# A change to a kernel

A Trainium2 kernel in Tile for eight cores. Each change is traced through the code before it is run; then its result is given, and at the end why.

## The inputs

From the reference program:

~~~python
kernel_name = 'mk_adj_resnorm_d1_adj_r2_4fba0b'
_drawn_inputs = setup_float32
def setup_float32(seed: int=0):
    np.random.seed(seed)
    _w = jnp.asarray
    def _rec_inputs():
        import jax
        import jax.numpy as jnp
        _gk = jax.random.key(0)
        x = -0.001547 + 1.001 * jax.random.normal(jax.random.fold_in(_gk, 1), (2048, 64), jnp.float32)
        _w = (1.0 + jnp.arange(2048, dtype=jnp.float32)) ** (-0.5)
        _w = _w / _w.mean()
        _pij = jnp.clip(0.000976562 * _w[:, None] * _w[None, :], 0.0, 1.0)
        _a = jax.random.uniform(jax.random.fold_in(_gk, 2), (2048, 2048)) < _pij
        _a = jnp.logical_or(_a, jnp.eye(2048, dtype=bool))
        _af = _a.astype(jnp.float32)
        _af = _af * jax.random.uniform(jax.random.fold_in(_gk, 3), (2048, 2048), jnp.float32, 0.05, 1)
        adj = _af
        return (x, adj)
    x, adj = _rec_inputs()
    def _L0_gnn_setup():
        import jax, jax.numpy as jnp
        import numpy as np
        def _laplacian(A):
            d = jnp.sum(A, axis=-1)
            dinv = 1.0 / jnp.sqrt(d)
            return A * dinv[:, None] * dinv[None, :]
        def _poly(A, theta):
            t = jax.nn.sigmoid(theta)
            N = A.shape[-1]
            P = jnp.eye(N, dtype=A.dtype)
            seg = P
            for i in range(theta.shape[0]):
                seg = seg @ A
                P = P + seg * t[i]
            return P
        key = jax.random.key(0)
        k1, k2, k3, k4 = jax.random.split(key, 4)
        N, DIN, DOUT, K_CHEB = (2048, 64, 64, 2)
        return {'x': jax.random.normal(k1, (N, DIN), dtype=jnp.float32), 'A': jax.random.uniform(k2, (N, N), dtype=jnp.float32), 'theta': jax.random.normal(k3, (K_CHEB,), dtype=jnp.float32), 'W': jax.random.normal(k4, (DOUT, DIN), dtype=jnp.float32) / np.float32(np.sqrt(DIN)), 'b': jnp.zeros((DOUT,), dtype=jnp.float32), 'k': 4}
    _L0_gnn_all = _L0_gnn_setup()
    _L0_gnn_in = {k: v for k, v in _L0_gnn_all.items() if k in ('theta', 'W', 'b')}
    del _L0_gnn_all
    return {'x': x, 'adj': adj, 'L0_gnn_theta': _L0_gnn_in['theta'], 'L0_gnn_W': _L0_gnn_in['W'], 'L0_gnn_b': _L0_gnn_in['b']}
def setup_float32(seed=0):
    import zlib
    import numpy as np
    out = dict(_drawn_inputs(seed))
    spreads = {'L0_gnn_b': (0.0, 0.1)}
    factors = {'L0_gnn_theta': 64.0}
    for name, (base, spread) in spreads.items():
        noise = np.random.default_rng([zlib.crc32(name.encode()), seed]).standard_normal(out[name].shape)
        drawn = base * np.exp(spread * noise) if base else spread * noise
        out[name] = jnp.asarray(drawn.astype(out[name].dtype))
    for name, factor in factors.items():
        out[name] = (out[name] * factor).astype(out[name].dtype)
    return out
def setup_inputs():
    return {k: jnp.asarray(v).astype(jnp.bfloat16) for k, v in setup_float32(0).items()}
~~~

## The kernel

This version passes the check below.

~~~python
import concourse.bass as bass
from concourse import mybir
from concourse.masks import make_identity
F32 = mybir.dt.float32
BF = mybir.dt.bfloat16
U32 = mybir.dt.uint32
I32 = mybir.dt.int32
ALU = mybir.AluOpType
ACTF = mybir.ActivationFunctionType
N, P, KT, D = 2048, 128, 16, 64
DEPTH = 3
def input_shard_spec():
    return {}
def kernel(tc, ins, outs):
    nc = tc.nc
    x, adj = ins["x"], ins["adj"]
    theta, W, b = ins["L0_gnn_theta"], ins["L0_gnn_W"], ins["L0_gnn_b"]
    out = outs[0]
    groups = [list(range(8))]
    pid = nc.partition_id()
    own = pid * 256
    with (
        tc.sbuf_pool(name="sb", bufs=1) as sb,
        tc.psum_pool(name="ps", bufs=1) as ps,
        tc.tile_pool(name="dr", bufs=1, space=bass.MemoryType.DRAM) as dr,
        tc.manual_schedule(engines={mybir.EngineType.PE, mybir.EngineType.DVE, mybir.EngineType.Activation, mybir.EngineType.SP}),
    ):
        def after(dep, on):
            tc.add_manual_dep(
                dep.ins,
                on.ins.name,
                mybir.DependencyInfo(mybir.DependencyClass.Sync, mybir.DependencyReason.DATA),
                reason="bounded load queue",
            )
        aown = sb.tile([P, 2, N], BF, name="aown")
        A = [[sb.tile([P, 4, 512], BF, name=f"A{n}_{g}") for g in range(4)] for n in range(4)]
        av = adj.rearrange("(g k p) c -> g p k c", g=4, p=P)
        def loadA(n, g, eng=None):
            return (eng or nc.sync).dma_start(out=A[n][g][:], in_=av[g][:, :, n * 512 : (n + 1) * 512])
        nc.scalar.preload_act_table(ACTF.Sigmoid)
        th = sb.tile([P, 2], BF, name="th")
        nc.scalar.dma_start(out=th[:], in_=theta[:].unsqueeze(0).broadcast_to([P, 2]))
        OWN = [(0, 512), (512, 512), (1024, 512), (1536, 256), (1792, 256)]
        for c0, w in OWN:
            nc.sync.dma_start(
                out=aown[:, :, c0 : c0 + w],
                in_=adj[bass.ds(own, 256), c0 : c0 + w].rearrange("(t p) c -> p t c", p=P),
            )
        wz = sb.tile([P, 512], BF, name="wz")
        nc.vector.memset(wz[:], 0.0)
        wbd = sb.tile([P, 2, D], BF, name="wbd")
        nc.vector.memset(wbd[:], 0.0)
        for h in range(2):
            nc.sync.dma_start(out=wbd[h * D : (h + 1) * D, h, :], in_=W[:, :])
        xa = sb.tile([P, KT, D], BF, name="xa")
        nc.sync.dma_start(
            out=xa[:, 0:12, :].rearrange("p (g k) d -> p g k d", k=4), in_=x[0:1536, :].rearrange("(g p k) d -> p g k d", p=P, k=4)
        )
        nc.sync.dma_start(out=xa[:, 12:16, :], in_=x[1536:N, :].rearrange("(k p) d -> p k d", p=P))
        loadA(0, 0)
        warm = ps.tile([P, 512], F32, name="warm", tag="tr", bufs=2)
        for _ in range(7):
            nc.tensor.matmul(warm[:], wz[:, :P], wz[:], start=True, stop=True)
        ident = sb.tile([P, P], BF, name="ident")
        make_identity(nc, ident[:])
        ones = sb.tile([P, 1], BF, name="ones")
        nc.vector.memset(ones[:], 1.0)
        rev = sb.tile([P, N], I32, name="rev")
        nc.gpsimd.iota(rev[:], pattern=[[-1, N]], base=N - 1, channel_multiplier=0)
        fac = sb.tile([P, 512], F32, name="fac")
        nc.gpsimd.tensor_scalar(
            fac[:], rev[:, 1536:], 2.0**-22, 1.0 - 2.0**-12 - 511 * 2.0**-22, op0=ALU.mult, op1=ALU.add
        )
        t01 = sb.tile([P, 2], F32, name="t01")
        nc.scalar.activation(t01[:], th[:], ACTF.Sigmoid)
        nc.scalar.preload_act_table(ACTF.Sqrt)
        onec = sb.tile([P, 1], F32, name="onec")
        nc.vector.memset(onec[:], 1.0)
        epsc = sb.tile([P, 1], F32, name="epsc")
        nc.vector.memset(epsc[:], 1e-5)
        def rsqrt(dst, src, nm, cols, bias=0.0):
            r = sb.tile([P, cols], F32, name=nm + "_sq")
            nc.scalar.activation(r[:], src, ACTF.Sqrt, bias=bias)
            nc.vector.reciprocal(dst, r[:])
        def hilo(src, cols, nm):
            hl = sb.tile([P, cols, 2], BF, name=nm)
            nc.vector.tensor_copy(hl[:, :, 0], src)
            nc.vector.tensor_sub(hl[:, :, 1], src, hl[:, :, 0])
            return hl
        dall = sb.tile([P, 8, 2], F32, name="dall")
        gall = sb.tile([P, 8, 2], F32, name="gall")
        crow = sb.tile([P, 8, 256], F32, name="crow")
        oall = [sb.tile([P, 8, D], BF, name=f"oall{t}") for t in range(2)]
        with (
            tc.collective(
                replica_groups=groups,
                shared_outs=[dall[:], gall[:], crow[:], oall[0][:], oall[1][:]],
                sems=5,
            ) as cc,
        ):
            AT = [sb.tile([P, 4, 256], BF, name=f"AT{q}") for q in range(4)]
            at = lambda k, t: AT[k // 4][:, k % 4, t * P : (t + 1) * P]
            pd = ps.tile([P, 2], F32, name="pd", tag="sp")
            def dmm(k0, k1):
                for t in range(2):
                    for k in range(k0, k1):
                        nc.tensor.matmul(
                            pd[:, t : t + 1], at(k, t), ones[:], start=(k == 0 and t == 0), stop=(k == KT - 1), skip_group_check=True
                        )
            pend = []
            for c0, w in OWN:
                k0, k1 = c0 // P, (c0 + w) // P
                for t in range(2):
                    pt = ps.tile([P, 4, P], BF, name=f"pt{k0}{t}", tag="acc", bufs=5)
                    for k in range(k0, k1):
                        nc.tensor.transpose(pt[:, k - k0, :], aown[:, t, k * P : (k + 1) * P], ident[:])
                    dst = AT[k0 // 4][:, k0 % 4 : k0 % 4 + k1 - k0, t * P : (t + 1) * P]
                    if t == 0:
                        nc.scalar.copy(dst, pt[:, : k1 - k0, :])
                    else:
                        nc.vector.tensor_copy(dst, pt[:, : k1 - k0, :])
                pend.append((k0, k1))
                if len(pend) == 2 and k1 < 13:
                    dmm(*pend.pop(0))
            for pr in pend:
                dmm(*pr)
            down = sb.tile([P, 2], F32, name="down")
            idown = nc.vector.tensor_copy(down[:], pd[:])
            cc.remote_dma_broadcast_einops(dall[:], down[:], remote_sem=cc.sems[0], repeat="R p c -> S p R c")
            cc.wait_inc(cc.sems[0], 16, acquire=[dall[:]])
            dv = dall[:].rearrange("p r t -> p (r t)")
            i01 = loadA(0, 1)
            after(i01, idown)
            chain = [i01, loadA(0, 2)]
            brow = sb.tile([P, D], BF, name="brow")
            nc.sync.dma_start(out=brow[:], in_=b[:].unsqueeze(0).broadcast_to([P, D]))
            xown = sb.tile([P, 2, D], BF, name="xown")
            nc.sync.dma_start(out=xown[:], in_=x[bass.ds(own, 256), :].rearrange("(t p) d -> p t d", p=P))
            rdo = sb.tile([P, 2], F32, name="rdo")
            nc.vector.reciprocal(rdo[:], down[:])
            dinvo = sb.tile([P, 2], F32, name="dinvo")
            rsqrt(dinvo[:], down[:], "dinvo", 2)
            zd = dr.tile([1536, D], BF, name="zd")
            wT = sb.tile([P, P], BF, name="wT")
            zs = sb.tile([P, 12, D], BF, name="zs")
            zb = sb.tile([P, 4, D], BF, name="zb")
            xT = [sb.tile([P, 4, P], BF, name=f"xT{h}") for h in range(2)]
            wbf = wbd[:].rearrange("p h d -> p (h d)")
            pwT = ps.tile([P, P], BF, name="pwT", tag="sp")
            nc.tensor.transpose(pwT[:], wbf, ident[:])
            nc.vector.tensor_copy(wT[:], pwT[:])
            for h in range(2):
                pxT = ps.tile([P, 4, P], BF, name=f"pxT{h}", tag="tr", bufs=2)
                for kk in range(4):
                    k = h * 8 + kk * 2
                    nc.tensor.transpose(pxT[:, kk, :], xa[:, k : k + 2, :].rearrange("p k d -> p (k d)"), ident[:])
                if h == 0:
                    nc.vector.tensor_copy(xT[h][:], pxT[:])
                else:
                    nc.scalar.copy(xT[h][:], pxT[:])
            def zpart(h):
                pz = ps.tile([P, 8, D], F32, name=f"pz{h}", tag="tr", bufs=2)
                for kk in range(4):
                    nc.tensor.matmul(pz[:, kk * 2 : kk * 2 + 2, :], xT[h][:, kk, :], wT[:], start=True, stop=True)
                if h == 0:
                    nc.scalar.copy(zs[:, 0:8, :], pz[:])
                else:
                    nc.scalar.copy(zs[:, 8:12, :], pz[:, 0:4, :])
                    nc.scalar.copy(zb[:], pz[:, 4:8, :])
            rd = sb.tile([P, KT], F32, name="rd")
            dinv = sb.tile([P, KT], F32, name="dinv")
            ATs = [sb.tile([P, 256], BF, name=f"ATs{k}") for k in range(KT)]
            def scale(k0, k1):
                for k in range(k0, k1):
                    nc.vector.tensor_scalar(ATs[k][:], AT[k // 4][:, k % 4, :], rd[:, k : k + 1], t01[:, 1:2], op0=ALU.mult, op1=ALU.mult)
            nc.vector.reciprocal(rd[:], dv)
            scale(0, 1)
            rsqrt(dinv[:], dv, "dinv", KT)
            dinvhl = hilo(dinv[:], KT, "dinvhl")
            scale(1, 5)
            T = [sb.tile([P, N], F32, name=f"T{t}") for t in range(2)]
            def T_act(t):
                nc.scalar.activation(T[t][:], aown[:, t, :], ACTF.Copy, scale=t01[:, 0:1])
            def T_diag(t):
                blk = T[t][:, bass.ds(own + t * P, P)]
                nc.vector.scalar_tensor_tensor(blk, ident[:], down[:, t : t + 1], blk, op0=ALU.mult, op1=ALU.add)
            pieces = [(t, n * 512, 512) for n in range(3) for t in range(2)] + [(0, 1536, 256), (0, 1792, 256), (1, 1536, 256), (1, 1792, 128), (1, 1920, 128)]
            cva = [sb.tile([P, 24], F32, name=f"cva{t}") for t in range(2)]
            cvb = [sb.tile([P, 24 + 8 * t], F32, name=f"cvb{t}") for t in range(2)]
            slots = [cva[t][:, n * 8 : n * 8 + 8] for n in range(3) for t in range(2)]
            slots += [cvb[t][:, 8 * j : 8 * j + 8] for t, j in ((0, 1), (0, 2), (1, 1), (1, 2), (1, 3))]
            tails = [sb.tile([P, 512], F32, name=f"tail{t}") for t in range(2)]
            accs = {}
            Thl = sb.tile([P, 2, 256], BF, name="Thl")
            def mm2(k0, k1):
                for k in range(k0, k1):
                    mm(0, k, k + 1)
                    mm(1, k, k + 1)
            def mm(pi, k0, k1):
                t, c0, w = pieces[pi]
                if k0 == 0:
                    accs[pi] = ps.tile([P, 512], F32, name=f"acc{pi}", tag="acc", bufs=5)
                n, o = divmod(c0, 512)
                pre = c0 >= 1792 and t == 1
                if pre and k0 == 0:
                    for j in range(2):
                        nc.tensor.matmul(accs[pi][:, :w], ident[:], Thl[:, j, c0 - 1792 : c0 - 1792 + w], start=(j == 0), stop=False)
                for k in range(k0, k1):
                    nc.tensor.matmul(
                        accs[pi][:, :w], ATs[k][:, t * P : (t + 1) * P], A[n][k // 4][:, k % 4, o : o + w], start=(k == 0 and not pre), stop=(k == KT - 1)
                    )
            crf = crow[:].rearrange("p r c -> p (r c)")
            crt = sb.tile([P, 512], F32, name="crt")
            uas = {}
            def post_add(pi):
                t, c0, w = pieces[pi]
                uas[pi] = sb.tile([P, 512], F32, name=f"ua{pi}", tag="ua", bufs=5)
                nc.vector.tensor_add(uas[pi][:, :w], accs[pi][:, :w], T[t][:, c0 : c0 + w])
            scs = {}
            def post_mul(pi, eng):
                t, c0, w = pieces[pi]
                if c0 >= 1536:
                    scs[pi] = tails[t][:, c0 - 1536 : c0 - 1536 + w]
                else:
                    sc = sb.tile([P, 512], F32, name=f"sc{pi}", tag="sc", bufs=3)
                    scs[pi] = sc[:]
                src = uas[pi] if pi in uas else accs[pi]
                cr = crt[:, c0 - 1536 : c0 - 1536 + w] if c0 >= 1536 else crf[:, c0 : c0 + w]
                eng.tensor_tensor(scs[pi], src[:, :w], cr, op=ALU.mult)
            def post_tag(pi):
                t, c0, w = pieces[pi]
                si = scs[pi].bitcast(I32)
                nc.vector.scalar_tensor_tensor(si, si, -N, rev[:, c0 : c0 + w], op0=ALU.bitwise_and, op1=ALU.bitwise_or)
            def post_max(pi):
                nc.vector.max(slots[pi], scs[pi])
            def matvec_pe(vec_hl, nm):
                pm = ps.tile([P, 2, 2], F32, name=nm, tag="sp")
                for t in range(2):
                    for k in range(KT):
                        nc.tensor.matmul(pm[:, t, :], at(k, t), vec_hl[:, k, :], start=(k == 0), stop=(k == KT - 1))
                return pm
            def hsum(pm, nm):
                r = sb.tile([P, 2], F32, name=nm + "s")
                nc.vector.tensor_reduce(r[:], pm[:], axis=mybir.AxisListType.X, op=ALU.add)
                return r
            zpart(0)
            zpart(1)
            mm2(0, 1)
            pu = hsum(matvec_pe(dinvhl, "pu"), "pu")
            g_ = sb.tile([P, 2], F32, name="g_")
            ig = nc.vector.tensor_mul(g_[:], pu[:], rdo[:])
            cc.remote_dma_broadcast_einops(gall[:], g_[:], remote_sem=cc.sems[1], repeat="R p c -> S p R c")
            cc.wait_inc(cc.sems[1], 16, acquire=[gall[:]])
            for n in range(4):
                for g in range(3 if n == 0 else 0, 4):
                    i = loadA(n, g)
                    after(i, ig if n == 0 else chain[-DEPTH])
                    chain.append(i)
                if n == 2:
                    nc.sync.dma_start(out=zd[:].rearrange("(g p k) d -> p g k d", p=P, k=4), in_=zs[:].rearrange("p (g k) d -> p g k d", k=4))
            s1 = sb.tile([P, 2], F32, name="s1")
            nc.vector.tensor_scalar(s1[:], pu[:], t01[:, 0:1], None, op0=ALU.mult)
            scale(5, 10)
            mm2(1, 7)
            ghl = hilo(gall[:].rearrange("p r t -> p (r t)"), KT, "ghl")
            scale(10, 16)
            pw = hsum(matvec_pe(ghl, "pw"), "pw")
            s2 = sb.tile([P, 2], F32, name="s2")
            nc.vector.scalar_tensor_tensor(s2[:], pw[:], t01[:, 1:2], s1[:], op0=ALU.mult, op1=ALU.add)
            s3 = sb.tile([P, 2], F32, name="s3")
            nc.vector.tensor_mul(s3[:], s2[:], dinvo[:])
            d2i = sb.tile([P, 2], F32, name="d2i")
            rsqrt(d2i[:], s3[:], "d2i", 2, onec[:])
            co = sb.tile([P, 2], F32, name="co")
            nc.vector.tensor_mul(co[:], d2i[:], dinvo[:])
            c3 = sb.tile([P, 2, 3], BF, name="c3")
            cr1 = sb.tile([P, 2], F32, name="cr1")
            nc.vector.tensor_copy(c3[:, :, 0], co[:])
            nc.vector.tensor_sub(cr1[:], co[:], c3[:, :, 0])
            nc.vector.tensor_copy(c3[:, :, 1], cr1[:])
            nc.vector.tensor_sub(c3[:, :, 2], cr1[:], c3[:, :, 1])
            T_act(0)
            mm2(7, 11)
            pc = ps.tile([P, 256], F32, name="pc", tag="sp")
            for t in range(2):
                for h in range(3):
                    nc.tensor.matmul(
                        pc[:, t * P : (t + 1) * P], c3[:, t, h : h + 1].broadcast_to([P, P]), ident[:], start=(h == 0), stop=(h == 2)
                    )
            crown = sb.tile([P, 256], F32, name="crown")
            nc.scalar.copy(crown[:], pc[:])
            cc.remote_dma_broadcast_einops(crow[:], crown[:], remote_sem=cc.sems[2], repeat="R p c -> S p R c")
            cc.wait_inc(cc.sems[2], 16, acquire=[crow[:]])
            T_act(1)
            mm2(11, 16)
            for pi in range(2, 9):
                mm(pi, 0, 16)
            xb = sb.tile([P, 2, D], F32, name="xb")
            def gather(t):
                va = cvb[t][:, 0:8]
                nc.vector.max(va, cva[t][:])
                idx = sb.tile([P, 4], U32, name=f"idx{t}")
                nc.vector.tensor_scalar(
                    idx[:], cvb[t][:, 0:4].bitcast(U32), N - 1, N - 1, op0=ALU.bitwise_and, op1=ALU.bitwise_xor
                )
                zg = sb.tile([P, 4, D], BF, name=f"zg{t}")
                for j in range(4):
                    nc.gpsimd.indirect_dma_start(
                        out=zg[:, j, :], out_offset=None, in_=zd[:], in_offset=bass.IndirectOffsetOnAxis(ap=idx[:, j : j + 1], axis=0)
                    )
                return zg
            def select(t):
                vf = sb.tile([P, 8], F32, name=f"vf{t}")
                nc.vector.max(vf[:], cvb[t][:])
                return vf[:, 3:4]
            def mask(t, thr):
                m = sb.tile([P, 512], BF, name=f"m{t}")
                for h in range(2):
                    hs = slice(h * 256, h * 256 + 256)
                    yield m
                    nc.vector.scalar_tensor_tensor(m[:, hs], tails[t][:, hs], thr, tails[t][:, hs], op0=ALU.is_ge, op1=ALU.mult)
                yield m
            def weights(t, thr):
                wa = sb.tile([P, 4], F32, name=f"wa{t}")
                v4 = cvb[t][:, 0:4]
                nc.vector.scalar_tensor_tensor(wa[:], v4, thr, v4, op0=ALU.is_ge, op1=ALU.mult)
                return wa
            def early(t, wa, zg):
                pr = sb.tile([P, 4, D], BF, name=f"pr{t}")
                nc.gpsimd.tensor_tensor(pr[:], zg[:], wa[:].unsqueeze(2).broadcast_to([P, 4, D]), op=ALU.mult)
                return pr
            def tail_pe(t, m, pr):
                mT = sb.tile([P, 4, P], BF, name=f"mT{t}")
                py = ps.tile([P, D], F32, name=f"py{t}", tag="acc", bufs=5)
                for h in range(2):
                    pm = ps.tile([P, 2, P], BF, name=f"pm{t}{h}", tag="tr", bufs=2)
                    for kk in range(2):
                        k = h * 2 + kk
                        nc.tensor.transpose(pm[:, kk, :], m[:, k * P : (k + 1) * P], ident[:])
                    if t and h:
                        nc.vector.tensor_copy(mT[:, h * 2 : h * 2 + 2, :], pm[:])
                    else:
                        nc.scalar.copy(mT[:, h * 2 : h * 2 + 2, :], pm[:])
                for j in range(4):
                    nc.tensor.matmul(py[:], ident[:], pr[:, j, :], start=(j == 0), stop=False)
                for k in range(4):
                    nc.tensor.matmul(py[:], mT[:, k, :], zb[:, k, :], start=False, stop=(k == 3))
                yield py
            def finish(t, py):
                y = sb.tile([P, D], F32, name=f"yf{t}")
                nc.vector.scalar_tensor_tensor(y[:], py[:], co[:, t : t + 1], xb[:, t, :], op0=ALU.mult, op1=ALU.add)
                yield
                st = sb.tile([P, 6], F32, name=f"st{t}")
                nc.vector.bn_stats(st[:], y[:])
                yield
                mv = sb.tile([P, 2], F32, name=f"mv{t}")
                nc.vector.bn_aggr(mv[:], st[:])
                yield
                rs = sb.tile([P, 1], F32, name=f"rs{t}")
                rsqrt(rs[:], mv[:, 1:2], f"rs{t}", 1, epsc[:])
                yield
                o = sb.tile([P, D], BF, name=f"o{t}")
                nc.vector.tensor_scalar(o[:], y[:], mv[:, 0:1], rs[:], op0=ALU.subtract, op1=ALU.mult)
                cc.remote_dma_broadcast_einops(oall[t][:], o[:], remote_sem=cc.sems[3 + t], repeat="R p c -> S p R c")
                cc.wait_inc(cc.sems[3 + t], 16, acquire=[oall[t][:]])
            def seq(*fs):
                for f, a in fs:
                    f(a)
            def vmul(pi):
                post_mul(pi, nc.vector)
            T_diag(0)
            T_diag(1)
            post_add(0)
            post_add(1)
            nc.gpsimd.tensor_copy(Thl[:, 0, :], T[1][:, 1792:])
            nc.gpsimd.tensor_tensor(Thl[:, 1, :], T[1][:, 1792:], Thl[:, 0, :], op=ALU.subtract)
            nc.gpsimd.tensor_tensor(crt[:], crf[:, 1536:], fac[:], op=ALU.mult)
            for t in range(2):
                nc.vector.tensor_add(xb[:, t, :], xown[:, t, :], brow[:])
            seq((vmul, 0), (vmul, 1), (post_tag, 0), (post_add, 2), (post_tag, 1), (post_max, 0), (vmul, 2), (post_max, 1))
            seq((post_tag, 2), (post_add, 3), (post_max, 2), (vmul, 3), (post_tag, 3), (post_max, 3))
            seq((post_add, 4), (vmul, 4), (post_tag, 4), (post_max, 4))
            zg0 = gather(0)
            seq((post_add, 5), (vmul, 5), (post_tag, 5), (post_max, 5))
            zg1 = gather(1)
            mm(9, 0, 16)
            mm(10, 0, 16)
            seq((post_add, 6), (vmul, 6), (post_max, 6), (post_add, 7), (vmul, 7), (post_max, 7))
            thr0 = select(0)
            wa0 = weights(0, thr0)
            m0 = list(mask(0, thr0))[0]
            seq((post_add, 8), (vmul, 8), (post_max, 8), (vmul, 9), (post_max, 9), (vmul, 10), (post_max, 10))
            thr1 = select(1)
            wa1 = weights(1, thr1)
            m1 = list(mask(1, thr1))[0]
            pr0 = early(0, wa0, zg0)
            pr1 = early(1, wa1, zg1)
            py0 = list(tail_pe(0, m0, pr0))[-1]
            f0 = finish(0, py0)
            next(f0)
            next(f0)
            for py1 in tail_pe(1, m1, pr1):
                pass
            list(f0)
            list(finish(1, py1))
        ov = out.rearrange("(r t p) d -> t p r d", t=2, p=P)
        for t in range(2):
            nc.sync.dma_start(out=ov[t], in_=oall[t][:])
~~~

## The check

Each version is built for the chip and then run in the instruction-level simulator with its race detector on. The run must end, and the outputs must be finite and agree with the reference within bounds. A version can fail by a data race, a semaphore race, a deadlock, NaN or inf, wrong values, a read of memory that it has not written, or a refusal by the build. The simulator fills memory that was never written with NaN and refuses most reads of bytes that still belong to an earlier tile. Tile gives a tile its slot at its first write; tiles of one tag take their slots in the order in which the code first writes them, while other ready work may be reordered; a deadlock over slots is found when the kernel is built. The race detector takes semaphore waits and drains, with what follows from them, as order. Queue order serves between TensorE's matmuls and transposes, except in the row-tile case below; on another engine it does not order a compute instruction's write after an earlier compute instruction's read, whatever the distance. It also counts as data races, when nothing orders them, two engines on one PSUM bank and 32-partition quadrant, reads included; two matmuls from different row tiles of one tiling mode into one bank and quadrant; and two Pool instructions in which different Q7 cores both read or both write the same 16 partitions, the cores being counted from each operand's start partition. A wait on an engine's compute instruction covers its earlier compute instructions. Most reads of SBUF or PSUM bytes last written under another tensor's name are refused, padding included.

## Change 1, to the kernel above

~~~diff
--- before.py
+++ after.py
@@ -90,7 +90,7 @@
         dall = sb.tile([P, 8, 2], F32, name="dall")
         gall = sb.tile([P, 8, 2], F32, name="gall")
         crow = sb.tile([P, 8, 256], F32, name="crow")
-        oall = [sb.tile([P, 8, D], BF, name=f"oall{t}") for t in range(2)]
+        oall = [sb.tile([P, 8 * D], BF, name=f"oall{t}") for t in range(2)]
         with (
             tc.collective(
                 replica_groups=groups,
@@ -320,10 +320,14 @@
                     yield m
                     nc.vector.scalar_tensor_tensor(m[:, hs], tails[t][:, hs], thr, tails[t][:, hs], op0=ALU.is_ge, op1=ALU.mult)
                 yield m
-            def weights(t, thr):
+            def weights(t, thr, eng=None):
                 wa = sb.tile([P, 4], F32, name=f"wa{t}")
                 v4 = cvb[t][:, 0:4]
-                nc.vector.scalar_tensor_tensor(wa[:], v4, thr, v4, op0=ALU.is_ge, op1=ALU.mult)
+                if eng is None:
+                    nc.vector.scalar_tensor_tensor(wa[:], v4, thr, v4, op0=ALU.is_ge, op1=ALU.mult)
+                else:
+                    eng.tensor_tensor(wa[:], v4, thr.broadcast_to([P, 4]), op=ALU.is_ge)
+                    eng.tensor_tensor(wa[:], v4, wa[:], op=ALU.mult)
                 return wa
             def early(t, wa, zg):
                 pr = sb.tile([P, 4, D], BF, name=f"pr{t}")
@@ -356,12 +360,12 @@
                 mv = sb.tile([P, 2], F32, name=f"mv{t}")
                 nc.vector.bn_aggr(mv[:], st[:])
                 yield
-                rs = sb.tile([P, 1], F32, name=f"rs{t}")
-                rsqrt(rs[:], mv[:, 1:2], f"rs{t}", 1, epsc[:])
+                sd = sb.tile([P, 1], F32, name=f"sd{t}")
+                nc.scalar.activation(sd[:], mv[:, 1:2], ACTF.Sqrt, bias=epsc[:])
                 yield
                 o = sb.tile([P, D], BF, name=f"o{t}")
-                nc.vector.tensor_scalar(o[:], y[:], mv[:, 0:1], rs[:], op0=ALU.subtract, op1=ALU.mult)
-                cc.remote_dma_broadcast_einops(oall[t][:], o[:], remote_sem=cc.sems[3 + t], repeat="R p c -> S p R c")
+                nc.vector.tensor_scalar(o[:], y[:], mv[:, 0:1], sd[:], op0=ALU.subtract, op1=ALU.divide)
+                cc.remote_dma_broadcast_einops(oall[t][:], o[:], remote_sem=cc.sems[3 + t], repeat="R (q k) d -> S (R q) (k d)", sizes={"k": 8})
                 cc.wait_inc(cc.sems[3 + t], 16, acquire=[oall[t][:]])
             def seq(*fs):
                 for f, a in fs:
@@ -391,8 +395,8 @@
             m0 = list(mask(0, thr0))[0]
             seq((post_add, 8), (vmul, 8), (post_max, 8), (vmul, 9), (post_max, 9), (vmul, 10), (post_max, 10))
             thr1 = select(1)
-            wa1 = weights(1, thr1)
             m1 = list(mask(1, thr1))[0]
+            wa1 = weights(1, thr1, nc.gpsimd)
             pr0 = early(0, wa0, zg0)
             pr1 = early(1, wa1, zg1)
             py0 = list(tail_pe(0, m0, pr0))[-1]
@@ -401,8 +405,11 @@
             next(f0)
             for py1 in tail_pe(1, m1, pr1):
                 pass
+            next(f0)
+            f1 = finish(1, py1)
+            next(f1)
             list(f0)
-            list(finish(1, py1))
-        ov = out.rearrange("(r t p) d -> t p r d", t=2, p=P)
+            list(f1)
+        ov = out.rearrange("(r t q k) d -> t r q (k d)", t=2, q=16, k=8)
         for t in range(2):
             nc.sync.dma_start(out=ov[t], in_=oall[t][:])
~~~

### Trace

1. The hunks, in order.
   - `oall` becomes two tiles of shape [128, 512] BF instead of [128, 8, 64] BF.
   - `weights` gains `eng`; with an engine it issues two `tensor_tensor` instructions on `wa`.
   - `finish` drops `rs` and the reciprocal; it writes `sd` by a Sqrt activation, and the output op divides by `sd`.
   - The output broadcast changes to `"R (q k) d -> S (R q) (k d)"` with k=8, still on `cc.sems[3 + t]`.
   - `wa1` moves after the mask of t=1 and goes to `nc.gpsimd`.
   - `finish(0)` and `finish(1)` are interleaved by generator steps.
   - `ov` becomes a [t, r, q, (k d)] view, stored from `oall[t]` of [128, 512].

2. Size and names of `oall`. Before, 8·64·2 = 1024 bytes per partition; after, 512·2 = 1024 bytes. Space does not grow. `shared_outs` lists `oall[0][:]` and `oall[1][:]` as before, with two dims. `sd{t}` replaces both `rs{t}` and `rs{t}_sq`, so one small tile fewer per t.

3. Shape of the broadcast. The input `o` is [128, 64] on each of R=8 ranks. With k=8, q=16. The output axes are S, then (R q) = 8·16 = 128 partitions, then (k d) = 8·64 = 512 elements. That equals `oall[t]`. Row p = q·8 + k of rank r lands on partition 16r + q at offset k·64 + d. Examples: rank 0, p=0 goes to partition 0, offset 0; rank 3, p=70 has q=8, k=6, so partition 56, offset 384; rank 7, p=127 goes to partition 127, offset 448.

4. Is the source pattern one that mis-addresses? The source is an SBUF tile `o` viewed as (q k) d. In row order q, k, d this walks partitions 0..127 with 64 elements each. The Trainium skill's DMA page warns that an SBUF-side pattern whose non-leading dim steps whole partitions mis-addresses, because the partition comes from dim 0 only. A source written [q=16, k=8, d=64] would have k stepping one partition in a later dim. On the source side q and k are adjacent and merge into one dim of 128 partitions, step one row. The destination has partition 16r+q in its lead and k, d inside the row, legal as [16][8][64]. So a legal pair exists: source [128, 64], destination [16, 8, 64], equal counts in equal order. Whether the helper emits that pair depends on the lowering of `remote_dma_broadcast_einops`, which is not printed. The helper takes a `sizes` argument and a grouping spec, and the group (q k) on the partition axis is spelled as input; the question stays open on an unseen line.

5. Semaphore count. `cc.wait_inc(cc.sems[3 + t], 16, acquire=[oall[t][:]])` is unchanged. The earlier use has eight ranks writing and a wait of 16, as here. Each semaphore still has one broadcast and one wait, so no second source of increments arises.

6. Final store. `"(r t q k) d -> t r q (k d)"` with t=2, q=16, k=8 gives r = 2048/256 = 8. Row index = 256r + 128t + 8q + k. Rank r owns rows 256r.., and its t half is 128t + p with p = 8q + k, so the row agrees. `ov[t]` is [8, 16, 512] in DRAM, `oall[t][:]` is [128, 512]. The ranks of the two patterns differ: 3-D against 2-D. Element counts match, 65536 each, and the order agrees: (r q) flat = partition 16r+q, then 512. In DRAM r steps 256·64 = 16384 elements and q steps 512, so r and q do not merge into a single step (16·512 = 8192, not 16384). Does `dma_start` accept unequal shapes? The passing code holds a comparable case: `wbd[h * D : (h + 1) * D, h, :]` against `W[:, :]` has equal shapes after indexing, so it does not settle it. Another, the store with `out=zd` and `in_=zs`, rearranges both sides to the same four dims, as does the xa load, whose in and out are both p g k d. The xa load gives no evidence that a mismatch is refused, and no printed line states a shape check; the data placement is right element for element.

7. `wa1` on Pool: `eng.tensor_tensor(wa[:], v4, thr.broadcast_to([P, 4]), op=ALU.is_ge)`. Inputs are SBUF: `cvb[1][:, 0:4]` and `vf1[:, 3:4]` broadcast along the free dim; all F32, output F32, no PSUM. Pool runs elementwise tensor_tensor with mult and subtract already here. `is_ge` yields 1.0 or 0.0, then the product v4·mask equals the old fused result. Between the two, `wa` is rewritten in place by the second instruction. Each core reads partitions 16k..16k+15 which it itself wrote, so the cross-core hazard of the skill's Pool note does not arise, and Tile tracks RAW and WAR on `wa` and inserts waits where required. In place output equal to an input, same pattern, same element order.

8. Order of `wa1`. `vf1` is written by DVE in `select(1)`; Pool reads it and `cvb[1]` after, with Tile's cross-engine wait. Nothing later writes `cvb[1]` or `vf1`. On Pool, `wa1` now precedes `early(0)`; `early(0)` needs `zg0` and `wa0`, neither depending on `wa1`. DVE's `m1` runs before; no cycle.

9. `finish` values. Before: (y−mean)·(1/sqrt(var+eps)). After: (y−mean)/sqrt(var+eps), same value. `op1=ALU.divide` with a pointer scalar `sd[:]` F32: both pointer scalars `mv[:,0:1]` and `sd` are F32, as one dtype is needed. The skill lists DIVIDE among DVE ALU ops for reciprocal; output BF. Sqrt table is already active, and the intervening `copy` and Copy activations are filler in every set.

10. Generators. f0: two `next` run y, then bn_stats. The tail loop runs t=1's PE. The third `next(f0)` runs bn_aggr. `next(f1)` issues y1 on DVE. `list(f0)` issues sd0, o0, broadcast 0, wait 0. `list(f1)` issues the rest. Each tile is written before read. Waits 3 then 4 follow the same order on every core, each after its own send, so no circular wait. `py1` in bank tag "acc" is read by `finish(1)` alone, after its stop matmul.

11. Weighing. The Pool mask, divide and generator order close by lines. Row placement closes by arithmetic. The riskiest new access is the regrouped broadcast into `oall[t]`, closed by the 128·64 = 16·8·64 walk and by `acquire=[oall[t][:]]` on its own semaphore; what remains is builder acceptance of the regrouping and of a 3-D store from a 2-D tile. The forecast is a pass, with the build refusal as the main alternative.

Verdict before the run: it passes the check (chance of passing: 66 in 100).

### Result

The version was refused by the build.

~~~text
AssertionError: tensor_tensor on nc.gpsimd: is_ge with in0 dt.float32, in1 dt.float32 and out dt.float32 has no Pool-engine datapath: with a floating-point out the Pool engine runs only pow, or add, subtract and mult on floating-point inputs (neuron-cc: NCC_IBIR766 "the Pool engine only supports pow/add/subtract/mult for float TensorTensor", or NCC_IXCG966 / NCC_IXCG083 when in0 is a 32- or 64-bit integer); use nc.vector.tensor_tensor
~~~

## Trying a fix

The message refuses `tensor_tensor` on `nc.gpsimd` with `is_ge`, because a float32 output on Pool allows only pow, add, subtract and mult. The change brought this about with `wa1 = weights(1, thr1, nc.gpsimd)`: `eng` is then Pool, and its first instruction compares `v4` with `thr`, both F32, into the F32 tile `wa`. Step 7 inferred Pool support from the printed mult and subtract instructions, which says nothing about a comparison. The second instruction is a mult on float32 and is legal there. `weights(0, thr0)` takes the fused Vector branch, and every other Pool `tensor_tensor` printed uses subtract or mult. The repair can supply the 1.0/0.0 mask from Vector; moving only that line to `nc.vector`, as the message advises, leaves the product on Pool as the change wanted.

~~~diff
--- before.py
+++ after.py
@@ -327,5 +327,5 @@
                     nc.vector.scalar_tensor_tensor(wa[:], v4, thr, v4, op0=ALU.is_ge, op1=ALU.mult)
                 else:
-                    eng.tensor_tensor(wa[:], v4, thr.broadcast_to([P, 4]), op=ALU.is_ge)
+                    nc.vector.tensor_tensor(wa[:], v4, thr.broadcast_to([P, 4]), op=ALU.is_ge)
                     eng.tensor_tensor(wa[:], v4, wa[:], op=ALU.mult)
                 return wa
~~~

Vector writes the mask, then Pool multiplies it in place over four columns; Tile orders the two engines on `wa`, and partitions match, so no race or cycle arises. No tile is added. The refusal came before `finish` and the output stores were traced, so the regrouped broadcast, the divide and the store of a [128, 512] tile into an [8, 16, 512] view are still untested by the build. Those three are the main doubt. Chance of passing: 77 in 100.

The patched version stopped with an error in the simulator.

~~~text
concourse.bass_interp.WorkerFailure: Worker process crashed during simulation: 1 (exit code 1), 2 (exit code 1), 3 (exit code 1), 4 (exit code 1), 5 (exit code 1), 6 (exit code 1), 7 (exit code 1), 8 (exit code 1)
Worker 1 raised NotImplementedError: DVE TensorScalarPtr wait:S[Activation_88]>=20 out=[dt.bfloat16@o0_840_set:[[64, 128], [1, 64]]] in=[dt.float32@yf0_812_set:[[64, 128], [1, 64]], dt.float32@mv0_834_set:[[2, 128], [1, 1]], dt.float32@sd0_838_set:[[1, 128], [1, 1]]] op0=AluOpType.subtract reverse0=False op1=AluOpType.divide reverse1=False apply_transpose=False is_tensor_scalar_addr=False is_scalar_tensor_tensor=False is_tensor_tensor_scan=False negate_second_output=False  update:S[DVE_88]++1 layer=timed_kernel: divide has no VectorE implementation on trn2 (neuron-cc rejects it); use GpSimd
(The other workers' errors are in this exception's `raised`, and on stderr.)
~~~

### A second try, on top of the first

The first fault is gone: the build ended, and the simulator now shows one that the refusal hid. Step 9 accepted it. Worker 1 stops at a Vector TensorScalarPtr whose output is `o0` and whose inputs are `yf0`, `mv0` and `sd0`, with op0 subtract and op1 divide; the message says that divide has no VectorE implementation on trn2. That is the `nc.vector.tensor_scalar` line of `finish`, to which the change gave `op1=ALU.divide`; `finish(1)` issues it too, and no other printed line divides. Step 9 took the skill's divide steps inside `Reciprocal` for a usable op. The repair can supply 1/`sd` by `nc.vector.reciprocal` and multiply. The message offers GpSimd, but this form is already proven in the passing kernel. The new `sd` activation stays.

~~~diff
--- before.py
+++ after.py
@@ -365,5 +365,7 @@
                 yield
                 o = sb.tile([P, D], BF, name=f"o{t}")
-                nc.vector.tensor_scalar(o[:], y[:], mv[:, 0:1], sd[:], op0=ALU.subtract, op1=ALU.divide)
+                rs = sb.tile([P, 1], F32, name=f"rs{t}")
+                nc.vector.reciprocal(rs[:], sd[:])
+                nc.vector.tensor_scalar(o[:], y[:], mv[:, 0:1], rs[:], op0=ALU.subtract, op1=ALU.mult)
                 cc.remote_dma_broadcast_einops(oall[t][:], o[:], remote_sem=cc.sems[3 + t], repeat="R (q k) d -> S (R q) (k d)", sizes={"k": 8})
                 cc.wait_inc(cc.sems[3 + t], 16, acquire=[oall[t][:]])
~~~

`rs` is written from `sd` and then multiplies, exactly as `rsqrt` did, so the values match the passing kernel, and the one-column tile only restores its space. Tile orders Vector after the Sqrt activation and `o` after `rs`. The build accepted the regrouped broadcast and the stores. What remains is their simulated placement, which steps 3 and 6 work out as correct, and any race in the regrouped sends. Chance of passing: 88 in 100.

The patched version passed the check.

The run confirms that both refusals are gone and that the regrouped sends and stores simulate correctly; the patched version was not run on a chip. The patch cures both faults. It gives up the compare on Pool, which adds a Vector-to-Pool handover on `wa`, and the fused divide. The regrouping, the split `weights` and the interleaved `finish` steps were not tested alone.

## Why change 1 failed

Two rules of operation and engine decide the case, and order of events plays no part in either. By the build's message, a Pool `tensor_tensor` with a floating-point output runs only pow, or add, subtract and mult on floating-point inputs. By the simulator's message, divide has no VectorE implementation on trn2. Before the change, the comparison stood on Vector and `rsqrt` supplied a reciprocal for a multiply, so neither rule was touched.

On a chip. The build refuses this version, so no program exists and nothing reaches a chip.

The trace in hindsight. Step 7 went wrong. It quoted the deciding line and listed dtypes, memory and the absence of PSUM, then accepted `is_ge` because "Pool runs elementwise tensor_tensor with mult and subtract already here". That was evidence for those two ALU operations only. Every `ALU.is_ge` in the kernel before the change stands on `nc.vector`, so the new pairing of operation and engine was visible and had no support.

Step 9 accepted `op1=ALU.divide` on a similar footing. The skill's vector page names divide steps inside the reciprocal, which does not show that `tensor_scalar` takes divide. The first patched run refused it.

Step 11 counted the Pool mask and the divide as closed "by lines", though no printed line supported either. It named build refusal as the main alternative but tied it to the regrouped broadcast and the store. Both stand in the patched version, `repeat="R (q k) d -> S (R q) (k d)"` included, and it passes, so those doubts are closed for the check. Step 10's "wait 0" and "Waits 3 then 4" were loose: `cc.wait_inc` by default only declares a count and holds no engine.

To carry over. When a change gives an engine a new ALU operation, check the exact instruction, operation, engine and dtypes together: a Pool `tensor_tensor` with float output takes only pow, or add, subtract and mult on floating-point inputs, Vector has no divide on trn2, and neither other operations on that engine nor divide steps inside `Reciprocal` vouch for the new one.
